# A change to a kernel

A Trainium2 kernel in raw Bass. Each change is traced through the code before it is run; then its result is given, and at the end why.

## The inputs

From the reference program:

~~~python
kernel_name = 'mk_flamingo_gated_d1_seqx_r4_4b00b1'
~~~

The reference program's inputs, by name, type and shape:

~~~text
x: float32 [8, 256, 512]
fside_S2_0: float32 [256]
ctx_2048: float32 [8, 256, 512]
g_xattn: float32 [1]
g_ffn: float32 [1]
L0_xattn_k: float32 [32, 512]
L0_ffn_router_w: float32 [512, 8]
L0_ffn_gate_w: float32 [8, 512, 1024]
L0_ffn_up_w: float32 [8, 512, 1024]
L0_ffn_down_w: float32 [8, 1024, 512]
~~~

## The kernel

This version passes the check below. Parts that the changes do not touch are left out, as marked.

~~~python
import concourse.bass as bass
from concourse import mybir
from contextlib import ExitStack
def flamingo_layer_kernel(
    nc: bass.Bass,
    x_rows: bass.AP,
    x_back: bass.AP,
    ctx_cols: bass.AP,
    ctx_back: bass.AP,
    skip: bass.AP,
    g_xattn: bass.AP,
    g_ffn: bass.AP,
    k: bass.AP,
    router_w: bass.AP,
    gate_w: bass.AP,
    up_w: bass.AP,
    down_w: bass.AP,
    out: bass.AP,
):
    f32 = mybir.dt.float32
    f32r = mybir.dt.float32r
    i32 = mybir.dt.int32
    bf16 = mybir.dt.bfloat16
    ALU = mybir.AluOpType
    ACT = mybir.ActivationFunctionType
    AX = mybir.AxisListType.X
    P = 128
    G, _, L = x_rows.shape
    H = k.shape[0]
    J = 8
    NB = P // (2 * J)
    LB = L // P
    COL = NB * J * J
    E, _, I = gate_w.shape
    IB = I // P
    TILES = G + E + 1
    G1 = G - 2
    SPARE = 2
    GS = G - 6
    SPACE = G1 + E + SPARE * E
    FILL = 3
    EPS = 1e-5
    ROWS = G * P
    NOBODY = 2 * ROWS
    KPAD = P + L
    ROW = L + 16
    CH = 4
    CW = LB * I // CH
    MW = CH * CW
    kparts = nc.dram_tensor("kparts", [H, 2, KPAD], f32)
    x2_dram = nc.dram_tensor("x2_dram", [G, P, L], f32)
    sorted_x = nc.dram_tensor("sorted_x", [FILL * (G - 2) * P, ROW], f32)
# ... lines 53 to 55 left out
    def put(name, shape, dt=f32, at=None):
        size = 4
        for n in shape[1:]:
            size *= n
        size = (size + 31) // 32 * 32
        if at is None:
            at = place
        t = nc.alloc_sbuf_tensor_at(name, shape, dt, offset=at[0])
        at[0] += size
        return t
    ident = put("ident", [P, P])
    ones = put("ones", [P, E * E])
# ... lines 68 to 83 left out
    mark_act = put("mark_act", [P, 1])
# ... lines 85 to 111 left out
    mid = put("mid", [P, I])
# ... lines 113 to 199 left out
    with ctx:
        def sem(name):
            return ctx.enter_context(nc.semaphore(name))
        psum = [ctx.enter_context(nc.psum_tensor(f"bank{n}", [P, 512], f32)) for n in range(4)]
        pairs = [ctx.enter_context(nc.psum_tensor(f"pair{n}", [P, 1024], f32)) for n in range(2)]
# ... lines 205 to 262 left out
        s_xn2 = sem("s_xn2")
# ... lines 264 to 268 left out
        s_xnc = sem("s_xnc")
        s_zfill = sem("s_zfill")
# ... lines 271 to 277 left out
        s_scat = sem("s_scat")
        s_tab = sem("s_tab")
        s_ln2 = sem("s_ln2")
        def wait(eng, s, value):
            if isinstance(value, int) and value <= 0:
                return
            eng.wait_ge(s, value)
        def stages(eng, body):
            for g in range(4):
                body(g, g % 2, g // 2)
            with eng.Fori(2, G // 2 - 1) as pair:
                body(2 * pair, 0, pair)
                body(2 * pair + 1, 1, pair)
            body(G - 2, 0, G // 2 - 1)
            body(G - 1, 1, G // 2 - 1)
        def blk(g, size=1):
            if isinstance(g, int):
                return slice(g * size, (g + 1) * size)
            return bass.ds(g * size, size)
        def known(g, test):
            return test(g) if isinstance(g, int) else True
        s_ready = [sem(f"s_ready_{n}") for n in ("gate", "up", "down")]
        def weight_chunk(kind, e, c):
            if kind < 2:
                w = gate_w if kind == 0 else up_w
                return w[blk(e), c * P:(c + 1) * P, :].rearrange("o p n -> (o p) n")
            rows = down_w[blk(e), 2 * c * P:(2 * c + 2) * P, :]
            return rows.rearrange("o (k p) n -> p (o k) n", p=P)
        def raw_chunk(kind, c):
            return raw[:, c, :] if kind < 2 else raw[:, c, :].rearrange("p (k n) -> p k n", k=2)
        GATE, UP, DOWN = range(3)
        ROUTE_STEPS = (4, 20, 24, 28, 41)
        def step(dve, n, instruction):
            instruction.then_inc(s_route, 1)
            dve.wait_ge(s_route, n)
        def pick_experts(dve, part, a, b):
            n = 0 if part == 0 else ROUTE_STEPS[1]
            V = nc.vector
# ... lines 316 to 325 left out
        def count_first(pe):
            pe.wait_ge(s_kv, 2 * G)
            pe.wait_ge(s_hot, 1)
            nc.tensor.matmul(v_bank[:, 0:(G1 + 1) * E], upper_b[:, :],
                             hot[:, 0:G1 + 1, :].rearrange("p g e -> p (g e)"), start=True, stop=False)
            for g in range(G1):
                nc.tensor.matmul(v_bank[:, (g + 1) * E:(G1 + 1) * E], ones_b[:, :],
                                        hot[:, g, :].unsqueeze(1).broadcast_to([P, G1 - g, E]),
                                        start=False, stop=False)
            for g in range(GS):
                last = nc.tensor.matmul(taken_bank, ones_b[:, :], hot[:, g, :], start=False, stop=(g == GS - 1))
            last.then_inc(s_cnt, 1)
        def count_last(pe):
            pe.wait_ge(s_hot, 2)
            nc.tensor.matmul(psum[2][:, 0:3 * E], upper_b[:, :],
                             hot[:, G1:G + 1, :].rearrange("p g e -> p (g e)"), start=True, stop=False)
            for g in range(2):
                last = nc.tensor.matmul(psum[2][:, (g + 1) * E:3 * E], ones_b[:, :],
                                        hot[:, G1 + g, :].unsqueeze(1).broadcast_to([P, 2 - g, E]),
                                        start=False, stop=(g == 1))
            last.then_inc(s_cnt, 1)
        def places_first(dve):
            n = ROUTE_STEPS[0]
            V = nc.vector
# ... lines 350 to 372 left out
        def choose(dve, groups):
            for g in groups:
                nc.vector.tensor_scalar(chosen[:, g, :], count_up[:, :], pos_f[:, g:g + 1], None, ALU.is_equal)\
                    .then_inc(s_choice, 1)
        def places_last(dve):
            n = ROUTE_STEPS[2]
            V = nc.vector
# ... lines 380 to 390 left out
        def tile_table(dve):
            n = ROUTE_STEPS[3]
            V = nc.vector
# ... lines 394 to 417 left out
            V.tensor_copy(tile_q[:, :], tq_f[0:1, 0:TILES]).then_inc(s_tab, 1)
        def scatter(eng, groups):
            for g in groups:
                nc.gpsimd.indirect_dma_start(
                    out=sorted_x[:, :], out_offset=bass.IndirectOffsetOnAxis(ap=pos[:, g:g + 1], axis=0),
                    in_=xn_rows[:, g * (L + 1):g * (L + 1) + ROW], in_offset=None).then_inc(s_scat, 16)
        def load_matrix(eng, kind, e, before=None, q_before=0):
            for c in range(CH):
                if before is not None:
                    eng.wait_ge(s_ready[before], q_before * CH + (c + 1))
                eng.dma_start(raw_chunk(kind, c), weight_chunk(kind, e, c)).then_inc(s_wraw[c], 16)
        def slot_parts(kind, slot, c):
            if kind == 2:
                return down_hi[:, c * CW:(c + 1) * CW], down_lo[:, c * CW:(c + 1) * CW]
            w = gate if kind == 0 else up
            o = slot * 2 * MW + c * CW
            return w[:, o:o + CW], w[:, o + MW:o + MW + CW]
        def first_raw(kind, c):
            return raw[:, c, :] if kind == GATE else up_raw[c][:, :]
        def first_high_parts(act, kind, chunks):
            for c in chunks:
                act.wait_ge(s_wraw[c] if kind == GATE else s_wup[c], 16)
                nc.scalar.activation(slot_parts(kind, 0, c)[0], first_raw(kind, c), ACT.Copy).then_inc(s_whi, 1)
        def first_low_parts(dve, kind, chunks):
            for c in chunks:
                hi, lo = slot_parts(kind, 0, c)
                dve.wait_ge(s_whi, kind * CH + c + 1)
                nc.vector.tensor_tensor(lo, first_raw(kind, c), hi.bitcast(f32), ALU.subtract)\
                    .then_inc(s_ready[kind], 1)
        gate_bank = pairs[0]
        up_bank = pairs[1]
# ... lines 449 to 458 left out
        s_up = sem("s_up")
        s_down = sem("s_down")
        s_silu = sem("s_silu")
        s_upc = sem("s_upc")
        s_hid = sem("s_hid")
        s_htr = sem("s_htr")
        s_hT = sem("s_hT")
        s_hlo = sem("s_hlo")
# ... lines 467 to 480 left out
        FIRST = 5
        def tiles(eng, body):
            eng.wait_ge(s_tab, 1)
            prior = eng.value_load(n_used[0:1, 0:1], min_val=G - 2, max_val=TILES - 2)
            last = eng.value_load(n_used[0:1, 1:2], min_val=G - 1, max_val=TILES - 1)
            body(0)
            with eng.Fori(1, TILES - 1) as t:
                with eng.If(t < last):
                    body(t)
            return last, prior
        def half_of(t, n):
            return t[:, n * (LB // 2):(n + 1) * (LB // 2), :].rearrange("p b t -> p (b t)")
        def flat(t):
            return t[:, :, :].rearrange("p b t -> p (b t)")
        with nc.Block() as block:
            @block.sync
            def _(eng):
                def rows(dram, g):
                    return dram[blk(g), :, :].rearrange("o p n -> (o p) n")
                def load_x(g, u, n):
                    wait(eng, s_xn, g - 1)
                    eng.dma_start(x_in[:, u, :], rows(x_back, g)).then_inc(s_x[u], 16)
                def load_cK(g, u):
                    wait(eng, s_kv, 2 * (g - 1))
                    eng.dma_start(cK[:, u, :], rows(ctx_back, g)).then_inc(s_cK[u], 16)
                def load_cT(g, u):
                    wait(eng, s_p, (g - 1) * 2 * LB)
                    wait(eng, s_skp, g - 1)
                    eng.dma_start(cT[:, u, :], rows(ctx_cols, g)).then_inc(s_c[u], 16)
                def load_t(g, u):
                    wait(eng, s_y, g * 2 * LB - 2 * LB)
                    back = bass.AP(kparts, 4 * g * KPAD + 1, [[1, P], [KPAD, 4], [1, L]])
                    eng.dma_start(strip[u][:, :, :].bitcast(f32), back).then_inc(s_t[u], 16)
                def load_t_first():
                    for hh, done in enumerate((s_tfirst, s_t[0])):
                        back = bass.AP(kparts, 2 * hh * KPAD + 1, [[1, P], [KPAD, 2], [1, L]])
                        eng.dma_start(strip[0][:, 2 * hh:2 * hh + 2, :].bitcast(f32), back).then_inc(done, 16)
                def store_x2(g, u):
                    eng.wait_ge(s_x2, g + 1)
                    eng.dma_start(rows(x2_dram, g), x_res[:, u, :]).then_inc(s_x2st[u], 16)
                def fill_rows(g):
                    eng.dma_start(sorted_x[blk(g - 1, FILL * P), :].rearrange("(k p) n -> p k n", p=P),
                                  fill[:, :].unsqueeze(1).broadcast_to([P, FILL, ROW])).then_inc(s_zfill, 16)
                def stage(g, u, n):
                    if known(g, lambda g: g < G - 2):
# ... lines 526 to 572 left out
                def load_three(q, before, q_before):
                    load_matrix(eng, GATE, q + 2, before, q_before)
                    load_matrix(eng, UP, q + 2, GATE, q + 2)
                    load_matrix(eng, DOWN, q + 1, UP, q + 2)
# ... lines 577 to 583 left out
            def _(eng):
                nc.gpsimd.memset(fill[:, 0:L], 0.0).then_inc(s_const, 1)
                nc.gpsimd.memset(fill[:, L:ROW], float(NOBODY)).then_inc(s_const, 1)
                nc.gpsimd.memset(ident[:, :], 0.0).then_inc(s_const, 1)
                nc.gpsimd.memset(ones[:, :], 1.0).then_inc(s_const, 1)
                nc.gpsimd.memset(ones_b[:, :], 1.0).then_inc(s_const, 1)
                eng.wait_ge(s_const, 5)
# ... lines 591 to 594 left out
                nc.gpsimd.affine_select(out=upper_b[:, :], in_=ones_b[:, :], compare_op=ALU.is_gt, fill=0.0,
                                        base=0, pattern=[[1, P]], channel_multiplier=-1).then_inc(s_const, 1)
                nc.gpsimd.affine_select(out=upto[:, :, :], in_=ones[:, :].rearrange("p (a b) -> p a b", b=E),
                                        compare_op=ALU.is_ge, fill=0.0, base=0, pattern=[[1, E], [-1, E]],
                                        channel_multiplier=0).then_inc(s_const, 1)
                nc.gpsimd.affine_select(out=ahead[:, :, :], in_=ones[:, :].rearrange("p (a b) -> p a b", b=E),
                                        compare_op=ALU.is_gt, fill=0.0, base=0, pattern=[[1, E], [-1, E]],
                                        channel_multiplier=0).then_inc(s_const, 1)
# ... lines 603 to 612 left out
                def skip_first(g, u, hh):
                    h = 2 * g + hh
                    eng.wait_ge(s_kv, h + 1)
                    wait(eng, s_skw, g - 1)
                    v = vc[:, u, :].rearrange("p (a r) -> p a r", r=2 * J)[:, :, hh * J:(hh + 1) * J]
                    same = kv[:, hh, :].rearrange("p (a d) -> p a d", d=J * J)[:, :, ::J + 1]
                    s_g = skip_b[:, blk(g, 2 * J)][:, hh * J:(hh + 1) * J]
                    nc.gpsimd.tensor_tensor(v, same, s_g.unsqueeze(1).broadcast_to([P, LB * NB, J]), ALU.mult)\
                        .then_inc(s_skip, 1)
                def kv_low(g, u, hh):
                    h = 2 * g + hh
                    eng.wait_ge(s_khi, h + 1)
                    if hh == 0:
                        wait(eng, s_add2, g - 2)
                    wait(eng, s_y, (h - 3) * LB)
                    nc.gpsimd.tensor_tensor(kv_lo[u][:, hh, :], kv[:, hh, :], kv_hi[u][:, hh, :].bitcast(f32),
                                            ALU.subtract).then_inc(s_klo, 1)
                def second_low():
                    some = slice(LB * COL // 2, LB * COL)
                    eng.wait_ge(s_khi, 2)
                    nc.gpsimd.tensor_tensor(kv_lo[0][:, 1, some], kv[:, 1, some],
                                            kv_hi[0][:, 1, some].bitcast(f32), ALU.subtract).then_inc(s_klo, 1)
                def skip_last(g, u, n):
                    eng.wait_ge(s_skc, g + 1)
                    eng.wait_ge(s_c[u], 16 * (n + 1))
                    wait(eng, s_att, g - 1)
                    nc.gpsimd.tensor_tensor(
                        prod[u][:, J, :].rearrange("p (a h j) -> p a h j", h=2, j=J),
                        cT[:, u, :].rearrange("p (a h j) -> p a h j", h=2, j=J),
                        skip_w[:, u, :, :].unsqueeze(3).broadcast_to([P, LB * NB, 2, J]), ALU.mult)\
                        .then_inc(s_skp, 1)
                def add_pairs(g, u):
                    eng.wait_ge(s_p, (g + 1) * 2 * LB)
                    nc.gpsimd.tensor_tensor(prod[u][:, 0:J // 2, :], prod[u][:, 0:J // 2, :],
                                            prod[u][:, J // 2:J, :], ALU.add).then_inc(s_add, 1)
                def add_half_pairs(g, u, hh):
                    eng.wait_ge(s_p, g * 2 * LB + (hh + 1) * LB)
                    terms = prod[u][:, 0:J, :].rearrange("p i (a r) -> p i a r", r=2 * J)[:, :, :, hh * J:(hh + 1) * J]
                    nc.gpsimd.tensor_tensor(terms[:, 0:J // 2], terms[:, 0:J // 2], terms[:, J // 2:J], ALU.add)\
                        .then_inc(s_add, 1)
                def before_conv(g, u):
                    for hh in range(2):
                        if isinstance(g, int) and g == 0 and hh == 0:
                            eng.wait_ge(s_small, 32)
                            eng.wait_ge(s_klo, 1)
                        skip_first(g, u, hh)
                        if isinstance(g, int) and g == 0:
                            if hh == 1:
                                second_low()
                        else:
                            kv_low(g, u, hh)
                        if isinstance(g, int) and g == 1 and hh == 0:
                            add_half_pairs(0, 0, 0)
                def stage(g, u, n):
                    if isinstance(g, int) and g == 1:
                        add_half_pairs(0, 0, 1)
                    elif known(g, lambda g: g >= 2):
                        add_pairs(g - 1, 1 - u)
                    if known(g, lambda g: g >= 1):
                        skip_last(g - 1, 1 - u, n - 1 + u)
                    if known(g, lambda g: g < G - 1):
                        before_conv(g + 1, 1 - u)
                before_conv(0, 0)
                stages(eng, stage)
                skip_last(G - 1, 1, G // 2 - 1)
                add_half_pairs(G - 1, 1, 0)
                eng.wait_ge(s_pos, 1)
                eng.wait_ge(s_xnc, G1 + 1)
                eng.wait_ge(s_zfill, 16 * (G - 2))
                scatter(eng, range(G1))
                eng.wait_ge(s_pos, 2)
                eng.wait_ge(s_xnc, G)
                scatter(eng, range(G1, G))
                one = ones[:, 0:1]
                def after(place, *waits):
                    for s, value in waits:
                        wait(eng, s, value)
                    nc.gpsimd.tensor_tensor(mark_pool[:, place:place + 1], one, one, ALU.mult)
                def low_x(t):
                    eng.wait_ge(s_xT, t + 1)
                    if not isinstance(t, int):
                        nc.gpsimd.tensor_tensor(flat(xT_lo), xT_raw[:, :], flat(xT_hi).bitcast(f32),
                                                ALU.subtract).then_inc(s_xlo, 1)
                    wait(eng, s_held, t)
                    nc.gpsimd.tensor_tensor(id_next[:, :], xs[:, L:L + 1], one, ALU.mult).then_inc(s_next, 1)
                def out_rows(t):
                    eng.wait_ge(s_ys, t + 1)
                    eng.wait_ge(s_x2s, 16 * (t + 1))
                    nc.gpsimd.tensor_tensor(ys[:, :], ys[:, :], x2s[:, :], ALU.add).then_inc(s_yadd, 1)
                    after(1, (s_yadd, t + 1))
                    nc.gpsimd.indirect_dma_start(
                        out=out.rearrange("g p n -> (g p) n"),
                        out_offset=bass.IndirectOffsetOnAxis(ap=id_rows[:, 0:1], axis=0),
                        in_=ys[:, :], in_offset=None, bounds_check=ROWS - 1, oob_is_err=False).then_inc(s_out, 16)
                def tile(t):
                    eng.wait_ge(s_next, t + 1)
                    nc.gpsimd.tensor_tensor(id_held[:, :], id_next[:, :], one, ALU.mult).then_inc(s_held, 1)
                    if not isinstance(t, int):
                        eng.wait_ge(s_silu, t + 1)
                        eng.wait_ge(s_upc, t + 1)
                        nc.gpsimd.tensor_tensor(hid[:, :], hid[:, :], mid[:, :], ALU.mult).then_inc(s_hid, 1)
                    low_x(t + 1)
                    if known(t, lambda t: t > 0):
                        out_rows(t - 1)
                    eng.wait_ge(s_hT, t + 1)
                    nc.gpsimd.tensor_tensor(flat(hT_lo), mid[:, :], flat(hT_hi).bitcast(f32), ALU.subtract)\
                        .then_inc(s_hlo, 1)
                    after(0, (s_held, t + 1), (s_out, 16 * t))
                    nc.gpsimd.tensor_copy(id_rows[:, :], id_held[:, :]).then_inc(s_ids, 1)
                    after(2, (s_ids, t + 1))
                    nc.gpsimd.indirect_dma_start(
                        out=x2s[:, :], out_offset=None, in_=x2_dram[:, :, :].rearrange("g p n -> (g p) n"),
                        in_offset=bass.IndirectOffsetOnAxis(ap=id_rows[:, 0:1], axis=0),
                        bounds_check=ROWS - 1, oob_is_err=False).then_inc(s_x2s, 16)
# ... lines 727 to 733 left out
                last, prior = tiles(eng, tile)
                after(0, (s_next, last + 1), (s_ready[DOWN], E * CH))
                nc.gpsimd.tensor_copy(id_end[:, :], id_next[:, :]).then_inc(s_id_end, 1)
                nc.gpsimd.memset(x2s_end[:, :], 0.0).then_inc(s_id_end, 1)
# ... lines 738 to 751 left out
            def _(act):
                def root1(g):
                    act.wait_ge(s_var1, g + 1)
                    nc.scalar.activation(sd1[:, :], ve1[:, :], ACT.Sqrt).then_inc(s_sd1, 1)
                def norm(dst, src, rs, nb, done):
                    nc.scalar.activation(dst, src, ACT.Identity, bias=nb[:, 0:1], scale=rs[:, 0:1]).then_inc(done, 1)
                def norm1(g, u):
                    act.wait_ge(s_nb1, g + 1)
                    wait(act, s_vtr, g)
                    norm(xn[:, :], x_in[:, u, :], rs1, nb1, s_xn)
                def norm2(g, u):
                    act.wait_ge(s_nb2, g + 1)
                    wait(act, s_x2tr, g - 1)
                    wait(act, s_xnc, g - 1)
                    norm(xn2[:, u, :], x_res[:, u, :], rs2, nb2, s_xn2)
                def xn2_out(g, u):
                    act.wait_ge(s_xn2, g + 1)
                    nc.scalar.activation(xn_all[:, blk(g), 0:L].rearrange("p o n -> p (o n)"), xn2[:, u, :],
                                         ACT.Copy).then_inc(s_xnc, 1)
                def k_high():
                    act.wait_ge(s_kin, 16)
                    nc.scalar.activation(k_hi[:, :], k_raw[:, :], ACT.Copy).then_inc(s_khalf, 1)
                def kv_high(g, u, hh):
                    h = 2 * g + hh
                    act.wait_ge(s_kv, h + 1)
                    wait(act, s_y, (h - 3) * LB)
                    nc.scalar.activation(kv_hi[u][:, hh, :], kv[:, hh, :], ACT.Copy).then_inc(s_khi, 1)
                def logits_out(g):
                    act.wait_ge(s_log, g + 1)
                    if known(g, lambda g: g < G - 2):
                        act.wait_ge(s_skf, g + 3)
                    nc.scalar.activation(logits[:, blk(g), :].rearrange("p o e -> p (o e)"), log_bank, ACT.Copy)\
                        .then_inc(s_logc, 1)
                def skip_out(g, u):
                    act.wait_ge(s_skf, g + 1)
                    wait(act, s_skp, g - 1)
                    nc.scalar.activation(skip_w[:, u, :, :].rearrange("p a h -> p (a h)"), skip_bank, ACT.Copy)\
                        .then_inc(s_skc, 1)
                def root2(g):
                    act.wait_ge(s_var2, g + 1)
                    nc.scalar.activation(sd2[:, :], ve2[:, :], ACT.Sqrt).then_inc(s_sd2, 1)
                def xn2T_out(g):
                    act.wait_ge(s_x2tr, g + 1)
                    wait(act, s_log, g)
                    nc.scalar.activation(xn2T[:, :, :].rearrange("p b t -> p (b t)"), x2T_bank, ACT.Copy)\
                        .then_inc(s_xn2T, 1)
                def stage(g, u, n):
                    more = known(g, lambda g: g < G - 1)
                    before = known(g, lambda g: g >= 1)
                    if known(g, lambda g: g >= 2):
                        xn2T_out(g - 2)
                    if more:
                        kv_high(g + 1, 1 - u, 0)
                    if known(g, lambda g: g >= 2):
                        logits_out(g - 2)
                    skip_out(g, u)
                    if more:
                        kv_high(g + 1, 1 - u, 1)
                    if known(g, lambda g: g < G - 2):
                        root1(g + 2)
                        norm1(g + 2, u)
# ... lines 813 to 819 left out
                    if isinstance(g, int) and g == G - 1:
                        first_high_parts(act, GATE, range(2, CH))
                act.dma_start(skip_b[:, :], bass.AP(skip.tensor, 0, [[0, P], [1, G * 2 * J]])).then_inc(s_small, 16)
                k_high()
# ... lines 824 to 830 left out
                for hh in range(2):
                    for n, (outer, done) in enumerate(((s_kv0, s_khi0), (s_kv, s_khi))):
                        some = slice(n * LB * COL // 2, (n + 1) * LB * COL // 2)
                        act.wait_ge(outer, hh + 1)
                        nc.scalar.activation(kv_hi[0][:, hh, some], kv[:, hh, some], ACT.Copy).then_inc(done, 1)
                act.wait_ge(s_gates, 32)
                nc.scalar.activation(tanh_x[:, :], tanh_x[:, :], ACT.Tanh).then_inc(s_tanh, 1)
# ... lines 838 to 841 left out
                act.wait_ge(s_y, G * 2 * LB)
                first_high_parts(act, UP, range(CH))
                root2(G - 1)
                norm2(G - 1, 1)
                xn2T_out(G - 1)
                xn2_out(G - 1, 1)
                logits_out(G - 1)
                nc.scalar.activation(mark_act[:, :], ones[:, 0:1], ACT.Silu)
                for n, (turned, done) in enumerate(((s_xtr0, s_xT0), (s_xtr, s_xT))):
                    act.wait_ge(turned, 1)
                    nc.scalar.activation(half_of(xT_hi_first, n), picked[n][:, 0:L // 2], ACT.Copy)\
                        .then_inc(done, 1)
                def load(t):
                    if not isinstance(t, int) or t > 1:
                        act.wait_ge(s_next, t)
                    at = at_one[0:1, 0:1] if isinstance(t, int) and t == 1 else tile_at[0:1, blk(t)]
                    place = bass.ds(act.value_load(at, min_val=0,
                                                   max_val=(FILL * (G - 2) - 1) * P), P)
                    act.dma_start(xs[:, :], sorted_x[place, 0:L + 1]).then_inc(s_xs, 16)
                def x_parts(t):
                    act.wait_ge(s_xtr, t + 1)
                    nc.scalar.activation(flat(xT_hi), x_bank[:, :], ACT.Copy)
                    wait(act, s_xlo, t)
                    nc.scalar.activation(xT_raw[:, :], x_bank[:, :], ACT.Copy).then_inc(s_xT, 1)
                def out_tile(t):
                    act.wait_ge(s_down, t + 1)
                    wait(act, s_out, 16 * t)
                    nc.scalar.activation(ys[:, :], out_bank[:, :], ACT.Copy, scale=tanh_f[:, 0:1]).then_inc(s_ys, 1)
                def tile(t):
                    if not isinstance(t, int):
                        act.wait_ge(s_gate, t + 1)
                        nc.scalar.activation(hid[:, :], gate_bank[:, :], ACT.Silu).then_inc(s_silu, 1)
                    if isinstance(t, int):
                        act.wait_ge(s_xtr, 2)
                        nc.scalar.activation(flat(xT_hi), x_bank[:, :], ACT.Copy).then_inc(s_xT, 1)
                        act.wait_ge(s_hid, 1)
                        nc.scalar.activation(mark_act[:, :], ones[:, 0:1], ACT.Copy).then_inc(s_upc, 1)
                    else:
                        act.wait_ge(s_up, t + 1)
                        wait(act, s_hlo, t)
                        nc.scalar.activation(mid[:, :], up_bank[:, :], ACT.Copy).then_inc(s_upc, 1)
                        x_parts(t + 1)
                    if known(t, lambda t: t > 0):
                        out_tile(t - 1)
                    load(t + 2)
                    act.wait_ge(s_htr, t + 1)
                    act.wait_ge(s_hid, t + 1)
                    for n in range(2):
                        nc.scalar.activation(hT_hi[:, n * LB:(n + 1) * LB, :].rearrange("p b t -> p (b t)"),
                                             h_bank[n][:, :], ACT.Copy)
                    for n in range(2):
                        last = nc.scalar.activation(mid[:, n * 512:(n + 1) * 512], h_bank[n][:, :], ACT.Copy)
                    last.then_inc(s_hT, 1)
                act.wait_ge(s_gate, 1)
                nc.scalar.activation(hid[:, :], gate_bank[:, :], ACT.Silu).then_inc(s_silu, 1)
                act.wait_ge(s_scat, 16 * G)
                act.wait_ge(s_one, 1)
                load(1)
                act.dma_start(id_first[:, :], sorted_x[0:P, L:ROW]).then_inc(s_id_first, 16)
                last, prior = tiles(act, tile)
                act.wait_ge(s_gate, last + 1)
                nc.scalar.activation(hid[:, :], gate_bank[:, :], ACT.Silu).then_inc(s_silu, 1)
                act.wait_ge(s_htr, last + 1)
                for n in range(2):
                    nc.scalar.activation(hT_hi_end[:, n * LB:(n + 1) * LB, :].rearrange("p b t -> p (b t)"),
                                         h_bank[n][:, :], ACT.Copy).then_inc(s_hi_end, 1)
                act.wait_ge(s_xs, 16 * last + 16)
                out_tile(prior)
            @block.vector
            def _(dve):
                def norm_first(src, mv, ve, done, steps, g):
                    nc.vector.bn_stats(stats[:, :], src).then_inc(steps, 1)
                    dve.wait_ge(steps, 3 * g + 1)
                    nc.vector.tensor_copy(mark_dve[:, :], stats[:, 0:1])
                    nc.vector.bn_aggr(mv[:, :], stats[:, :]).then_inc(steps, 1)
                    dve.wait_ge(steps, 3 * g + 2)
                    nc.vector.tensor_scalar(ve[:, :], mv[:, 1:2], EPS, None, ALU.add).then_inc(done, 1)
                def norm_last(mv, sd, rs, nb, s_sd, s_norm, done, steps, g):
                    dve.wait_ge(s_sd, g + 1)
                    wait(dve, s_norm, g)
                    nc.vector.reciprocal(rs[:, :], sd[:, :]).then_inc(steps, 1)
                    dve.wait_ge(steps, 3 * g + 3)
                    nc.vector.tensor_scalar(nb[:, :], mv[:, 0:1], rs[:, 0:1], -1.0, ALU.mult, ALU.mult)\
                        .then_inc(done, 1)
                def ln1(g, u, n):
                    dve.wait_ge(s_x[u], 16 * (n + 1))
                    norm_first(x_in[:, u, :], mv1, ve1, s_var1, s_ln1, g)
                    norm_last(mv1, sd1, rs1, nb1, s_sd1, s_xn, s_nb1, s_ln1, g)
                def k_low():
                    dve.wait_ge(s_khalf, 1)
                    nc.vector.tensor_tensor(k_lo[:, :], k_raw[:, :], k_hi[:, :].bitcast(f32), ALU.subtract)\
                        .then_inc(s_kpart, 1)
# ... lines 934 to 949 left out
                def first_outer(hh):
                    dve.wait_ge(s_vtr, 1)
                    dve.wait_ge(s_cK[0], 16)
                    a = LB * NB // 2
                    v = v_bank.rearrange("p (a r) -> p a r", r=2 * J)[:, :, hh * J:(hh + 1) * J]
                    c = cK[:, 0, :].rearrange("p (a r) -> p a r", r=2 * J)[:, :, hh * J:(hh + 1) * J]
                    both = kv[:, hh, :].rearrange("p (a i j) -> p a i j", i=J, j=J)
                    for n, done in enumerate((s_kv0, s_kv)):
                        some = slice(n * a, (n + 1) * a)
                        nc.vector.tensor_tensor(both[:, some], v[:, some].unsqueeze(3).broadcast_to([P, a, J, J]),
                                                c[:, some].unsqueeze(2).broadcast_to([P, a, J, J]), ALU.mult)\
                            .then_inc(done, 1)
                def first_low(hh, n, high, done):
                    some = slice(n * (LB * COL // 2), (n + 1) * (LB * COL // 2))
                    dve.wait_ge(high, hh + 1)
                    nc.vector.tensor_tensor(kv_lo[0][:, hh, some], kv[:, hh, some],
                                            kv_hi[0][:, hh, some].bitcast(f32), ALU.subtract).then_inc(done, 1)
                def product(g, u, n, hh, lb):
                    h = 2 * g + hh
                    if hh == 0 and lb == 0:
                        dve.wait_ge(s_c[u], 16 * (n + 1))
                        wait(dve, s_att, g - 1)
                    dve.wait_ge(s_y, h * LB + lb + 1)
                    c = cT[:, u, lb * P:(lb + 1) * P].rearrange("p (b r) -> p b r", r=2 * J)
                    c = c[:, :, hh * J:(hh + 1) * J].unsqueeze(3).broadcast_to([P, NB, J, J])
                    dst = prod[u][:, 0:J, lb * P:(lb + 1) * P].rearrange("p i (b r) -> p b i r", r=2 * J)
                    nc.vector.tensor_tensor(dst[:, :, :, hh * J:(hh + 1) * J],
                                            y_bank[lb][:, :].rearrange("p (b i j) -> p b i j", i=J, j=J),
                                            c, ALU.mult).then_inc(s_p, 1)
                def residual(g, u, n):
                    if isinstance(g, int) and g == 0:
                        dve.wait_ge(s_tanh, 2)
                    dve.wait_ge(s_att, g + 1)
                    dve.wait_ge(s_r[u], 16 * (n + 1))
                    nc.vector.scalar_tensor_tensor(out=x_res[:, u, :], in0=att_bank, scalar=tanh_x[:, 0:1],
                                                   in1=x_res[:, u, :], op0=ALU.mult, op1=ALU.add)\
                        .then_inc(s_x2, 1)
                def ln2_first(g, u):
                    dve.wait_ge(s_x2, g + 1)
                    norm_first(x_res[:, u, :], mv2, ve2, s_var2, s_ln2, g)
                def ln2_last(g):
                    norm_last(mv2, sd2, rs2, nb2, s_sd2, s_xn2, s_nb2, s_ln2, g)
                def add_last_pairs(g, u):
                    dve.wait_ge(s_add, G + 1)
                    dve.wait_ge(s_p, (g + 1) * 2 * LB)
                    terms = prod[u][:, 0:J, :].rearrange("p i (a r) -> p i a r", r=2 * J)[:, :, :, J:2 * J]
                    nc.vector.tensor_tensor(terms[:, 0:J // 2], terms[:, 0:J // 2], terms[:, J // 2:J], ALU.add)\
                        .then_inc(s_add, 1)
                def add_fours(g, u):
                    dve.wait_ge(s_add, G + 2 if isinstance(g, int) and g == G - 1 else g + 2)
                    nc.vector.tensor_tensor(prod[u][:, 0:2, :], prod[u][:, 0:2, :], prod[u][:, 2:4, :], ALU.add)\
                        .then_inc(s_add2, 1)
                def skip_sum(g, u):
                    dve.wait_ge(s_skip, 2 * (g + 1))
                    wait(dve, s_skf, g - 1)
                    nc.vector.tensor_reduce(skip_r[:, u, :, :],
                                            vc[:, u, :].rearrange("p (a h i) -> p a h i", h=2, i=J), AX, ALU.add)\
                        .then_inc(s_skw, 1)
                def stage(g, u, n):
                    more = known(g, lambda g: g < G - 1)
                    before = known(g, lambda g: g >= 1)
                    final = isinstance(g, int) and g == G - 1
                    first = isinstance(g, int) and g == 0
# ... lines 1013 to 1019 left out
                    product(g, u, n, 0, 2)
                    if known(g, lambda g: g >= 2):
                        add_fours(g - 1, 1 - u)
                    if more:
# ... lines 1024 to 1026 left out
                    product(g, u, n, 0, 3)
                    if known(g, lambda g: g < G - 2):
                        ln1(g + 2, u, n + 1)
                    second = isinstance(g, int) and g == 1
# ... lines 1031 to 1064 left out
                ln2_first(G - 1, 1)
                ln2_last(G - 1)
                choose(dve, range(7, GS))
                first_low_parts(dve, GATE, range(1, CH - 1))
                pick_experts(dve, 1, G1, G)
                first_low_parts(dve, GATE, range(CH - 1, CH))
                for n, (high, done) in enumerate(((s_xT0, s_xlo0), (s_xT, s_xlo))):
                    dve.wait_ge(high, 1)
                    nc.vector.tensor_tensor(half_of(xT_lo_first, n), picked[n][:, 0:L // 2],
                                            half_of(xT_hi_first, n).bitcast(f32), ALU.subtract).then_inc(done, 1)
                places_last(dve)
                first_low_parts(dve, UP, range(CH))
                tile_table(dve)
                def split_matrix(kind, slot, count, chunks=range(CH)):
                    for c in chunks:
                        hi, lo = slot_parts(kind, slot, c)
                        dve.wait_ge(s_wraw[c], count * 16)
                        nc.vector.tensor_copy(hi, raw[:, c, :]).then_inc(s_whi, 1)
                        dve.wait_ge(s_whi, count * CH + (c + 1))
                        nc.vector.tensor_tensor(lo, raw[:, c, :], hi.bitcast(f32), ALU.subtract)\
                            .then_inc(s_ready[kind], 1)
                dve.wait_ge(s_att, G)
                dve.wait_ge(s_xtr, 1)
                split_matrix(DOWN, 0, 2, range(1))
                dve.wait_ge(s_silu, 1)
                dve.wait_ge(s_up, 1)
                nc.vector.tensor_tensor(hid[:, :], hid[:, :], up_bank[:, :], ALU.mult).then_inc(s_hid, 1)
                dve.wait_ge(s_xT, 2)
                nc.vector.tensor_tensor(flat(xT_lo), x_bank[:, :], flat(xT_hi).bitcast(f32), ALU.subtract)\
                    .then_inc(s_xlo, 1)
                split_matrix(DOWN, 0, 2, range(1, CH))
                for u in range(2):
                    dve.wait_ge(s_x2st[u], 16 * (G // 2))
                dve.wait_ge(s_log, G)
                split_matrix(GATE, 1, 3)
                dve.wait_ge(s_scat, 16 * G)
                split_matrix(UP, 1, 4)
                with dve.Fori(0, E // 2 - 1) as pair:
                    for u in range(2):
                        q = 2 * pair + u
                        end = dve.value_load(end_q[0:1, blk(q)], min_val=1, max_val=TILES)
                        dve.wait_ge(s_gate, end)
                        split_matrix(GATE, u, 3 * q + FIRST)
                        dve.wait_ge(s_up, end)
                        split_matrix(UP, u, 3 * q + (FIRST + 1))
                        dve.wait_ge(s_down, end)
                        split_matrix(DOWN, 0, 3 * q + (FIRST + 2))
                end = dve.value_load(end_q[0:1, E - 2:E - 1], min_val=1, max_val=TILES)
                dve.wait_ge(s_down, end)
                split_matrix(DOWN, 0, 3 * E - 1)
                last = dve.value_load(n_used[0:1, 1:2], min_val=G - 1, max_val=TILES - 1)
                dve.wait_ge(s_silu, last + 1)
                dve.wait_ge(s_up, last + 1)
                nc.vector.tensor_tensor(hid[:, :], hid[:, :], up_bank[:, :], ALU.mult).then_inc(s_hid_end, 1)
                for n in range(2):
                    dve.wait_ge(s_hi_end, n + 1)
                    nc.vector.tensor_tensor(hT_lo_end[:, n * LB:(n + 1) * LB, :].rearrange("p b t -> p (b t)"),
                                            h_bank[n][:, :], hT_hi_end[:, n * LB:(n + 1) * LB, :]
# ... lines 1123 to 1129 left out
            def _(pe):
                def transposes(bank, src, done):
                    for b in range(LB):
                        last = nc.tensor.transpose(bank[:, b * P:(b + 1) * P], src(slice(b * P, (b + 1) * P)),
                                                   ident[:, :])
                    last.then_inc(done, 1)
                def keep_busy(n):
                    for _ in range(n):
                        nc.tensor.transpose(y_bank[3][:, 0:P], ident[:, :], ident[:, :])
                def v_in(g):
                    pe.wait_ge(s_xn, g + 1)
                    wait(pe, s_kv, 2 * g)
                    transposes(v_bank, lambda cols: xn[:, cols], s_vtr)
                def conv(g, u, n, hh, blocks):
                    h = 2 * g + hh
                    for lb in blocks:
                        halves = isinstance(g, int) and g == 0
                        if lb == 0:
                            pe.wait_ge(s_klo0 if halves else s_klo, h + 1)
                            if halves and hh == 0:
                                pe.wait_ge(s_tfirst, 16)
# ... lines 1151 to 1163 left out
                def logits_of(g):
                    pe.wait_ge(s_xn2T, g + 1)
                    wait(pe, s_logc, g)
                    pe.wait_ge(s_skc, min(g + 2, G) if isinstance(g, int) else g + 2)
                    for b in range(LB):
                        last = nc.tensor.matmul(log_bank, xn2T[:, b, :], router[:, b, :],
                                                start=(b == 0), stop=(b == LB - 1))
                    last.then_inc(s_log, 1)
                def skip_turn(g, u):
                    pe.wait_ge(s_skw, g + 1)
                    wait(pe, s_skc, g)
                    nc.tensor.matmul(skip_bank, flip[:, :], skip_r[:, u, :, :].rearrange("p a h -> p (a h)"),
                                     start=True, stop=True).then_inc(s_skf, 1)
                def sum_heads(g, u):
                    five = isinstance(g, int) and g in (0, G - 1)
                    if five:
                        pe.wait_ge(s_add, 2 if g == 0 else G + 2)
                    else:
                        pe.wait_ge(s_add2, g)
                    pe.wait_ge(s_skp, g + 1)
                    wait(pe, s_x2, g)
                    terms = [0, 1, 2, 3, J] if five else [0, 1, J]
                    for lb in range(LB):
                        for i in terms:
# ... lines 1188 to 1191 left out
                def x2_in(g, u):
                    pe.wait_ge(s_xn2, g + 1)
                    wait(pe, s_xn2T, g)
                    transposes(x2T_bank, lambda cols: xn2[:, u, cols], s_x2tr)
                def stage(g, u, n):
# ... lines 1197 to 1217 left out
                    conv(g, u, n, 1, (2, 3))
                    if known(g, lambda g: g < G - 2):
                        v_in(g + 2)
                    if before:
# ... lines 1222 to 1227 left out
                def expert_of(t):
                    return pe.value_load(tile_q[0:1, blk(t)], min_val=0, max_val=E - 1)
                def x_in_array(t):
                    pe.wait_ge(s_xs, 16 * t)
                    wait(pe, s_xT, t)
                    for b in range(LB):
                        last = nc.tensor.transpose(x_bank[:, b * P:(b + 1) * P], xs[:, b * P:(b + 1) * P],
                                                   ident[:, :])
                    last.then_inc(s_xtr, 1)
                def take(groups, blocks=range(LB), done=None):
                    for g in groups:
                        pe.wait_ge(s_choice, g + 1)
                        for b in blocks:
                            n, c = divmod(b, LB // 2)
                            last = nc.tensor.matmul(picked[n][:, c * P:(c + 1) * P], xn_all[:, g, b * P:(b + 1) * P],
                                                    chosen[:, g, :], start=(g == 0 and c == 0),
                                                    stop=(g == GS - 1 and c == LB // 2 - 1))
                    if done is not None:
                        last.then_inc(done, 1)
                def project_half(bank, weights, slot, x, half, first=None):
                    x_hi, x_lo = x
                    for b in range(LB):
                        hi = slot * (2 * MW) + (b * I + half * 512)
                        lo = slot * (2 * MW) + (MW + b * I + half * 512)
                        if first is not None:
                            pe.wait_ge(s_ready[first], b + 1)
                        if first == GATE and b == LB // 2:
                            pe.wait_ge(s_xlo, 1)
                        for n, (a, o) in enumerate(((x_hi, hi), (x_hi, lo), (x_lo, hi))):
                            last = nc.tensor.matmul(bank[:, half * 512:(half + 1) * 512], a[:, b, :],
                                                    weights[:, bass.ds(o, 512)],
                                                    start=(b == 0 and n == 0), stop=(b == LB - 1 and n == 2))
                    return last
                def project(bank, weights, slot, done):
                    for half in range(I // 512):
                        last = project_half(bank, weights, slot, (xT_hi, xT_lo), half)
                    last.then_inc(done, 1)
                x_first = (xT_hi_first, xT_lo_first)
                def down_part(bank, hi, lo, blocks):
                    for b in blocks:
                        for n, (a, w) in enumerate(((hi, down_hi), (hi, down_lo), (lo, down_hi))):
                            last = nc.tensor.matmul(bank[:, :], a[:, b, :], w[:, b * 512:(b + 1) * 512],
                                                    start=(b == 0 and n == 0), stop=(b == IB - 1 and n == 2))
                    return last
                def down(t):
                    q = expert_of(t)
                    pe.wait_ge(s_hlo, t + 1)
                    wait(pe, s_ys, t)
                    for c in range(CH):
                        pe.wait_ge(s_ready[DOWN], q * CH + (c + 1))
                        last = down_part(out_bank, hT_hi, hT_lo, (2 * c, 2 * c + 1))
                    last.then_inc(s_down, 1)
                def turn_hid():
                    for b in range(IB):
                        last = nc.tensor.transpose(h_bank[b // LB][:, (b % LB) * P:(b % LB + 1) * P],
                                                   hid[:, b * P:(b + 1) * P], ident[:, :])
                    last.then_inc(s_htr, 1)
                def front_of_first():
                    pe.wait_ge(s_xlo0, 1)
                    pe.wait_ge(s_x2, G)
                    project_half(gate_bank, gate, 0, x_first, 0, GATE)
                    project_half(gate_bank, gate, 0, x_first, 1).then_inc(s_gate, 1)
                    pe.wait_ge(s_logc, G)
                    project_half(up_bank, up, 0, x_first, 0, UP)
                    project_half(up_bank, up, 0, x_first, 1).then_inc(s_up, 1)
                    x_in_array(1)
                def tile(t):
                    if isinstance(t, int):
                        pe.wait_ge(s_hid, 1)
                        turn_hid()
                        return
                    q = expert_of(t)
                    slot = q % 2
                    pe.wait_ge(s_xlo, t + 1)
                    wait(pe, s_silu, t)
                    pe.wait_ge(s_ready[GATE], (q + 1) * CH)
                    project(gate_bank, gate, slot, s_gate)
                    wait(pe, s_upc, t)
                    pe.wait_ge(s_ready[UP], (q + 1) * CH)
                    project(up_bank, up, slot, s_up)
                    x_in_array(t + 1)
                    down(t - 1)
                    pe.wait_ge(s_hid, t + 1)
                    pe.wait_ge(s_hT, t)
                    turn_hid()
                pe.wait_ge(s_xnc, GS)
                pe.wait_ge(s_p, (2 * G - 1) * LB + 2)
                take(range(2))
                logits_of(G - 2)
                take(range(2, 3))
                sum_heads(G - 1, 1)
                take(range(3, 7))
                x2_in(G - 1, 1)
                take(range(7, 8))
                logits_of(G - 1)
                take(range(8, GS - 1))
                take(range(GS - 1, GS), range(LB // 2), s_xtr0)
                count_last(pe)
# ... lines 1326 to 1331 left out
                pe.wait_ge(s_silu, end)
                pe.wait_ge(s_ready[GATE], E * CH)
                project(gate_bank, gate, slot, s_gate)
                pe.wait_ge(s_upc, end)
                pe.wait_ge(s_ready[UP], E * CH)
                project(up_bank, up, slot, s_up)
                pe.wait_ge(s_hlo, end)
                pe.wait_ge(s_ys, prior)
                pe.wait_ge(s_ready[DOWN], E * CH)
                down_part(out_bank, hT_hi, hT_lo, range(2))
                pe.wait_ge(s_hid_end, 1)
# ... lines 1343 to 1350 left out
_NAMES = {
# ... lines 1352 to 1355 left out
def kernel(**inputs):
# ... lines 1357 to 1362 left out
    def by_group(a):
        a = np.asarray(a).reshape(nb, groups, 16, length).transpose(1, 0, 2, 3)
        return a.reshape(groups, nb * 16, length)
    arrays = {n: np.asarray(inputs[m]) for n, m in _NAMES.items()}
    arrays["x_rows"] = by_group(inputs["x"])
# ... lines 1368 to 1374 left out
    for name, a in arrays.items():
        arrays[name] = a = np.ascontiguousarray(a)
        args.append(nc.dram_tensor(name, a.shape, mb.dt.from_np(a.dtype), kind="ExternalInput").ap())
    args.append(nc.dram_tensor("out", arrays["x_rows"].shape, mb.dt.float32, kind="ExternalOutput").ap())
    flamingo_layer_kernel(nc, *args)
    got = run_bass_kernel_spmd(nc, [arrays], core_ids=[0]).results[0]["out"]
    return got.reshape(groups, nb, 16, length).transpose(1, 0, 2, 3).reshape(nb, d, length)
~~~

## The check

Each version is built for the chip and then run in the instruction-level simulator with its race detector on. The run must end, and the outputs must be finite and agree with the reference within bounds. A version can fail by a data race, a semaphore race, a deadlock, NaN or inf, wrong values, a read of memory that it has not written, or a refusal by the build. The simulator fills memory that was never written with NaN and refuses most reads of bytes that still belong to an earlier tile.

## Change 1, to the kernel above

~~~diff
--- before.py
+++ after.py
@@ -677,7 +677,7 @@
                 skip_last(G - 1, 1, G // 2 - 1)
                 add_half_pairs(G - 1, 1, 0)
                 eng.wait_ge(s_pos, 1)
-                eng.wait_ge(s_xnc, G1 + 1)
+                eng.wait_ge(s_xnc, G1)
                 eng.wait_ge(s_zfill, 16 * (G - 2))
                 scatter(eng, range(G1))
                 eng.wait_ge(s_pos, 2)
@@ -872,18 +872,21 @@
                         act.wait_ge(s_gate, t + 1)
                         nc.scalar.activation(hid[:, :], gate_bank[:, :], ACT.Silu).then_inc(s_silu, 1)
                     if isinstance(t, int):
+                        act.wait_ge(s_hid, 1)
+                        nc.scalar.activation(mark_act[:, :], ones[:, 0:1], ACT.Copy).then_inc(s_upc, 1)
+                        hid_parts(t)
                         act.wait_ge(s_xtr, 2)
                         nc.scalar.activation(flat(xT_hi), x_bank[:, :], ACT.Copy).then_inc(s_xT, 1)
-                        act.wait_ge(s_hid, 1)
-                        nc.scalar.activation(mark_act[:, :], ones[:, 0:1], ACT.Copy).then_inc(s_upc, 1)
-                    else:
-                        act.wait_ge(s_up, t + 1)
-                        wait(act, s_hlo, t)
-                        nc.scalar.activation(mid[:, :], up_bank[:, :], ACT.Copy).then_inc(s_upc, 1)
-                        x_parts(t + 1)
-                    if known(t, lambda t: t > 0):
-                        out_tile(t - 1)
+                        load(2)
+                        return
+                    act.wait_ge(s_up, t + 1)
+                    wait(act, s_hlo, t)
+                    nc.scalar.activation(mid[:, :], up_bank[:, :], ACT.Copy).then_inc(s_upc, 1)
+                    x_parts(t + 1)
+                    out_tile(t - 1)
                     load(t + 2)
+                    hid_parts(t)
+                def hid_parts(t):
                     act.wait_ge(s_htr, t + 1)
                     act.wait_ge(s_hid, t + 1)
                     for n in range(2):
@@ -1089,10 +1092,11 @@
                 dve.wait_ge(s_silu, 1)
                 dve.wait_ge(s_up, 1)
                 nc.vector.tensor_tensor(hid[:, :], hid[:, :], up_bank[:, :], ALU.mult).then_inc(s_hid, 1)
+                split_matrix(DOWN, 0, 2, range(1, CH - 1))
                 dve.wait_ge(s_xT, 2)
                 nc.vector.tensor_tensor(flat(xT_lo), x_bank[:, :], flat(xT_hi).bitcast(f32), ALU.subtract)\
                     .then_inc(s_xlo, 1)
-                split_matrix(DOWN, 0, 2, range(1, CH))
+                split_matrix(DOWN, 0, 2, range(CH - 1, CH))
                 for u in range(2):
                     dve.wait_ge(s_x2st[u], 16 * (G // 2))
                 dve.wait_ge(s_log, G)
@@ -1290,11 +1294,11 @@
                     pe.wait_ge(s_logc, G)
                     project_half(up_bank, up, 0, x_first, 0, UP)
                     project_half(up_bank, up, 0, x_first, 1).then_inc(s_up, 1)
-                    x_in_array(1)
                 def tile(t):
                     if isinstance(t, int):
                         pe.wait_ge(s_hid, 1)
                         turn_hid()
+                        x_in_array(1)
                         return
                     q = expert_of(t)
                     slot = q % 2
~~~

### Trace

1. Hunks in order.
 - GpSimd: the wait before `scatter(eng, range(G1))` drops from `s_xnc >= G1 + 1` to `s_xnc >= G1`. Buffers: `xn_rows`/`xn_all`, `sorted_x`.
 - ACT `tile(0)`: the `s_upc` mark and the new helper `hid_parts(0)` (`hT_hi`, `mid`, `h_bank`, `s_hT`) now precede the `x_bank` copy (`s_xT`) and `load(2)`. The loop trips keep their old order.
 - DVE: DOWN chunks 1 and 2 are split before `s_xT >= 2`; chunk 3 stays after it (`raw`, `down_hi`, `down_lo`, `s_whi`, `s_ready[DOWN]`).
 - PE: `x_in_array(1)` moves from `front_of_first` to after `turn_hid()` in `tile(0)` (`x_bank`, `xs`, `s_xtr`).

2. Scatter footprint. The source is `xn_rows[:, g * (L + 1):g * (L + 1) + ROW]` with `ROW = L + 16`. Groups start L+1 elements apart, yet each read takes L+16, so group g reads its own L+1 elements and 15 more. The extra elements are columns 0 to 14 of group g+1, if `xn_rows` is the flat form of `xn_all`; the id sits in column L, which fits `xs[:, L:L + 1]`. The declaration is in left-out lines, but the step L+1 together with `xn_all[:, blk(g), 0:L]` fits no other plain layout.

3. Trips of `scatter(eng, range(G1))`, G1 = G-2.
 - g=0 reads 15 elements of group 1, a middle g reads those of g+1; `s_xnc >= G1` says that groups 0 to G1-1 are written.
 - g=G1-1 reads group G1, columns 0 to 14. Their writer is `xn2_out(G1)`, whose `.then_inc(s_xnc, 1)` brings the count to G1+1.
 - The old value was exactly that count. With the new one, the last scatter may read while ACT writes these bytes.

4. Does another wait before the scatter order it after `xn2_out(G-2)`?
 - `skip_last(G - 1, ...)` waits `s_skc >= G`, from `skip_out(G-1)` in ACT's stage G-1. `xn2_out(G-2)` needs `s_xn2 >= G-1`. Its call is in left-out ACT lines: 813 to 819 lie after `skip_out` in the stage, and 838 to 841 lie before the tail. In either place it follows `skip_out(G-1)`, so `s_skc` gives no edge.
 - `add_half_pairs(G - 1, 1, 0)` waits on `s_p`, products of DVE from `y_bank`; the printed waits of `product` name `s_c`, `s_att`, `s_y`, none of them from `xn2_out`.
 - `s_zfill` comes from SP's fills of `sorted_x`, which read `fill` only.
 - `s_pos >= 1` comes from `places_first`, partly left out. Its chain is `count_first`, which waits `s_kv >= 2 * G` and `s_hot >= 1`; the first selection covers groups below G1. The last logits needed are those of G-3, and `logits_out(g - 2)` at g = G-1 runs before `skip_out(G-1)`, again ahead of `xn2_out(G-2)`.
 No printed line supplies the missing edge.

5. Do PE or DVE meet the missing count on the way? PE waits `s_xnc >= GS` before `take`, and GS = G-6, far lower. ACT's `norm2(g)` waits `s_xnc >= g - 1`, but DVE's `ln2_last(G - 1)` waits only `s_xn2 >= G-1`, given by `norm2(G-2)`, which comes before `xn2_out(G-2)`. The second scatter's `eng.wait_ge(s_xnc, G)` stands after the read at issue. The stray columns L+1 and above of `sorted_x` do not enter the result (`xs` loads `0:L + 1`), so values would not betray it; the overlapping accesses remain.

6. ACT `tile(0)`: can the new order hang?
 - DVE gives `s_hid` = 1; PE runs `turn_hid()` and gives `s_htr` = 1; ACT `hid_parts(0)` gives `s_hT` = 1.
 - PE `x_in_array(1)` needs `s_xs >= 16` from `load(1)`, issued before `tiles`, and `s_xT >= 1`, given before. It brings `s_xtr` to 2, and ACT brings `s_xT` to 2.
 - GpSimd `low_x(1)` waits `s_xT >= 2`, `s_held >= 1`, then brings `s_next` to 2, which `load(2)` awaits. GpSimd's later `s_hT >= 1` is already met.
 The chain has no cycle. `hid_parts` is defined before `tiles(act, tile)` calls it, so its name resolves.

7. Buffers of the reordered tile. `mid` is written by `hid_parts(0)`; tile 1 overwrites it only after `wait(act, s_hlo, t)` with t=1, so GpSimd's read is closed. `x_bank` is filled again in `tile(1)`, after `pe.wait_ge(s_xlo, t + 1)` = 2, hence after DVE's read. `hid` is rewritten by SiLU after `s_gate >= 2`, which PE issues behind `turn_hid`; matmuls complete in program order, as the Trainium skill says on its TensorE page. `h_bank` is defined in left-out lines; `s_hid` comes from DVE behind its reads of `picked` and `places_last`.

8. DVE chunks 1 and 2. `dve.wait_ge(s_wraw[c], count * 16)` with count 2 guards `raw`; `s_whi` reaches 8+c+1 in the order 9, 10, 11, 12 as before. PE reads `down_hi` only after `s_ready[DOWN]`. Whether `down_hi` shares bytes with a buffer that the `s_xT` wait protected (that wait implied `s_scat >= 16 * G`) depends on left-out placements, so no finding rests on it.

9. Weighing. Hunks 2 to 4 close on printed waits apart from the unseen placement. Hunk 1 removes the only printed order between ACT's write of `xn_all` group G1, columns 0 to 14, and the 15-element overrun of the scatter of group G1-1. The forecast is a data race on `xn_all`, met first; an edge hidden in `places_first` or the DVE lines is the remaining way to a pass.

Verdict before the run: it fails with a data race (chance of passing: 9 in 100).

### Result

The version failed with a data race.

~~~text
RaceCondition: Single-core race (core 0)
WRITE(xn_rows_109) without proper synchronization with prior op READ(xn_rows_109) that updates s_scat to 224, but this WRITE only waited on s_scat >= 0. The prior op is SDMA packets on SWDGE queue 0 (qPoolDynamic) engines 0,1,2,3,4,5,6,7,8,9,10,11,12,13,14,15 (#13 on engine 0).
Prior Instruction I-825 :  PL DMACopy out=[dt.float32@sorted_x_set:[[528, 5376], [1, 528]]] in=[dt.float32@xn_rows_109_set+6669:[[8223, 128], [1, 528]], dt.int32@pos_60_set+13:[[16, 128], [1, 1]], R[Pool_last_index_823]] queue=qPoolDynamic mode=Copy oob_is_err=True cce_op=AluOpType.bypass single_packet=False ant_dge_precooked=False  update:S[s_scat]+=16
Current Instruction I-1235 : ACT Activation wait:S[s_xn2]>=15 out=[dt.float32@xn_rows_109_set+7182:[[8223, 128], [1, 512]]] in=[dt.float32@xn2_152_set:[[1024, 128], [1, 512]], 0, 1, 0] func=ActivationFunctionType.Copy  update:S[s_xnc]++1
~~~

## Trying a fix

Steps 3 and 4 found this fault. I-825 is the scatter of group 13, G1-1, bringing `s_scat` to 224 = 16 * 14; its 528-element read from offset 6669 reaches 7196, past 7182, where I-1235, `xn2_out` of group 14, starts writing. The wait needs `G1 + 1` again.

~~~diff
--- before.py
+++ after.py
@@ -678,5 +678,5 @@
                 add_half_pairs(G - 1, 1, 0)
                 eng.wait_ge(s_pos, 1)
-                eng.wait_ge(s_xnc, G1)
+                eng.wait_ge(s_xnc, G1 + 1)
                 eng.wait_ge(s_zfill, 16 * (G - 2))
                 scatter(eng, range(G1))
~~~

With `s_xnc >= G1 + 1` the write of group 14 is counted before the scatter of group 13 is issued, so the overrun reads settled bytes. The wait held before the change and its writer does not depend on this scatter, so it adds no cycle. The remaining risk is the reordered tile 0 and DOWN chunks 1 and 2, whose buffers `down_hi`, `hT_hi` and `h_bank` may share bytes through left-out placements; a race there could have been hidden by the first one. Chance of passing: 77 in 100.

The patched version passed the check.

The run confirms that the read and the write named in the message are now ordered and that hunks 2 to 4 pass together; none was tested alone, and the patched version was not run on a chip. The patch cures the fault with more order than needed, giving up hunk 1: scatters 0 to 12 also wait for group 14. Keeping `s_xnc >= G1` for scatters 0 to 12 and placing the `G1 + 1` wait before scatter 13 alone would order the same pair.

## Why change 1 failed

The deciding rule comes from the code and the message: a read's whole footprint must be ordered with its writers, also where a row is read wider than its stride. Before the change, `eng.wait_ge(s_xnc, G1 + 1)` placed the write of group G1 before the overrunning read. No wait on `s_scat` stands before `xn2_out`, so nothing orders the pair the other way round.

On a chip the two accesses are equally unordered. The disputed words land in columns 513 to 527 of `sorted_x`, outside `xs`'s `0:L + 1`; `id_first` does load `L:ROW`, and its use is not printed, so harm to values is unsettled (not run).

The trace in hindsight. Steps 2 to 4 decided it: the 15-element overrun, the exact old count and the missing edge all match the message. Of two side remarks in step 5, the first is false and the second is unsupported. "waits only `s_xn2 >= G-1`": `norm_last` also has `dve.wait_ge(s_sd, g + 1)`, here `s_sd2 >= G`. "do not enter the result (`xs` loads `0:L + 1`)" rests on one load, while `id_first` takes `sorted_x[0:P, L:ROW]`, columns 512 to 527. Neither changes the finding, because the message shows the pair unordered all the same.

The layout guessed in step 2 is confirmed by 8223 = 16 × 513 + 15. Step 4 rested partly on left-out lines; the message settles that no hidden edge ordered this pair. The reordering that raised step 8's placement doubt stays in the patched version, which the simulator accepted; a chip run is not shown.

To carry over. When a wait that orders writers before a read is changed, compute every element that the read's pattern covers; a row read wider than its stride must be ordered with the writer of each group it reaches.
